# A change to a kernel

A Trainium2 kernel in Tile. Each change is traced through the code before it is run; then its result is given, and at the end why.

## The inputs

From the reference program:

~~~python
kernel_name = 'mk_gnn_preln_d1_gnn_r16_510f3c'
~~~

The reference program's inputs, by name, type and shape:

~~~text
x: float32 [6250, 128]
src: int32 [206250]
dst: int32 [206250]
L0_gnn_Wl0: float32 [256, 128]
L0_gnn_bl0: float32 [256]
L0_gnn_Wr0: float32 [256, 128]
L0_gnn_gamma0: float32 [256]
L0_gnn_beta0: float32 [256]
L0_gnn_Wl1: float32 [256, 256]
L0_gnn_bl1: float32 [256]
L0_gnn_Wr1: float32 [256, 256]
L0_gnn_gamma1: float32 [256]
L0_gnn_beta1: float32 [256]
L0_gnn_Wl2: float32 [128, 256]
L0_gnn_bl2: float32 [128]
L0_gnn_Wr2: float32 [128, 256]
~~~

## The kernel

This version passes the check below. Parts that the changes do not touch are left out, as marked.

~~~python
from contextlib import ExitStack
import concourse.bass as bass
import concourse.tile as tile
from concourse import mybir
from concourse.masks import make_identity
from concourse._compat import with_exitstack
F32 = mybir.dt.float32
I32 = mybir.dt.int32
AF = mybir.ActivationFunctionType
ALU = mybir.AluOpType
AX = mybir.AxisListType
PSUM = bass.MemoryType.PSUM
DRAM = bass.MemoryType.DRAM
P = 128
N = 6250
E = 206250
NB = (N + P - 1) // P
NP = NB * P
TAIL = N - (NB - 1) * P
EP, EC = 125, 1650
CPG = 2
GE = CPG * P
NG = (E + NB * (GE - 1)) // GE
NCH = NG * CPG
EMPTY = 255
LB = 14
EPS = 1e-5
CW = 512
assert EP * EC == E and NG % LB == 0
@with_exitstack
def general_kernel(
    ctx: ExitStack,
    tc: tile.TileContext,
    x,
# ... lines 35 to 49 left out
):
    nc = tc.nc
    const = ctx.enter_context(tc.tile_pool(name="const", bufs=1))
    dram = ctx.enter_context(tc.tile_pool(name="dram", bufs=1, space=DRAM))
    ps_tr = ctx.enter_context(tc.tile_pool(name="ps_tr", bufs=2, space=PSUM))
    ps_lin = ctx.enter_context(tc.tile_pool(name="ps_lin", bufs=3, space=PSUM))
    ps_agg = ctx.enter_context(tc.tile_pool(name="ps_agg", bufs=3, space=PSUM))
    slots = dram.tile([P * NCH, 1], I32, name="slots")
    table0 = dram.tile([NP, 128], F32, name="table0")
    table1 = dram.tile([NP, 256], F32, name="table1")
    table2 = dram.tile([NP, 128], F32, name="table2")
    slots_pc = slots.rearrange("(p c) o -> p (c o)", p=P)
    ident = const.tile([P, P], F32, name="ident")
    make_identity(nc, ident)
    ones = const.tile([P, P], F32, name="ones")
    nc.vector.memset(ones, 1.0)
    iota_i = const.tile([P, P], I32, name="iota_i")
    nc.gpsimd.iota(iota_i, pattern=[[1, P]], base=0, channel_multiplier=0)
    iota = const.tile([P, P], F32, name="iota")
    nc.vector.tensor_copy(iota, iota_i)
    part_i = const.tile([P, 1], I32, name="part_i")
    nc.gpsimd.iota(part_i, pattern=[[0, 1]], base=0, channel_multiplier=1)
    part = const.tile([P, 1], F32, name="part")
    nc.vector.tensor_copy(part, part_i)
    before = const.tile([P, P], F32, name="before")
    nc.vector.tensor_scalar(before, iota, part, None, op0=ALU.is_gt)
    idx = const.tile([P, NCH], I32, name="idx")
    words = const.tile([P, NCH], I32, name="words")
    lo = const.tile([P, NCH], F32, name="lo")
    gbin = const.tile([1, NG], I32, name="gbin")
    rcnt = const.tile([P, NB], F32, name="rcnt")
    x_sb = const.tile([P, NB, 128], F32, name="x_sb")
    hT = const.tile([P, 2, NP], F32, name="hT")
    wl0_sb = const.tile([P, 256], F32, name="wl0_sb")
    wr0_sb = const.tile([P, 256], F32, name="wr0_sb")
    wl1_sb = const.tile([P, 2, 256], F32, name="wl1_sb")
    wr1_sb = const.tile([P, 2, 256], F32, name="wr1_sb")
    w2_sb = const.tile([P, 2, 256], F32, name="w2_sb")
    vec = {}
    for name, ap in (("bl0", bl0), ("bl1", bl1), ("gamma0", gamma0), ("beta0", beta0),
                     ("gamma1", gamma1), ("beta1", beta1)):
        vec[name] = const.tile([P, 2], F32, name=f"v_{name}")
    bl2_b = const.tile([P, 128], F32, name="bl2_b")
# ... lines 93 to 105 left out
    with tc.tile_pool(name="edges", bufs=1) as ep, tc.tile_pool(name="edges2", bufs=2) as ep2:
        dst_i = ep.tile([EP, EC], I32, name="dst_i")
        src_i = ep.tile([EP, EC], I32, name="src_i")
# ... lines 109 to 113 left out
        hi_i = ep.tile([EP, EC], I32, name="hi_i")
        hi = ep.tile([EP, EC], F32, name="hi")
# ... lines 116 to 120 left out
        cnt = ep.tile([EP, NB], F32, name="cnt")
        for b in range(NB):
            eq = ep2.tile([EP, EC], F32, name="eq")
            nc.vector.tensor_scalar(eq, hi, float(b), None, op0=ALU.is_equal, op1=ALU.add,
                                    accum_out=cnt[:, b:b + 1])
        pc = ps_lin.tile([P, 512], F32, name="lin")
        nc.tensor.matmul(pc[:, :NB], ones[:EP, :], cnt, start=True, stop=True)
        total = ep.tile([P, NB], F32, name="total")
        nc.vector.tensor_copy(total, pc[:, :NB])
        pl = ps_lin.tile([P, 512], F32, name="lin")
        nc.tensor.matmul(pl[:EP, :NB], before[:EP, :EP], cnt, start=True, stop=True)
        groups_i = ep.tile([P, NB], I32, name="groups_i")
        groups = ep.tile([P, NB], F32, name="groups")
        ends = ep.tile([P, NB], F32, name="ends")
        base = ep.tile([P, NB], F32, name="base")
# ... lines 136 to 142 left out
        pos = ep.tile([EP, EC], F32, name="pos")
        for b in range(NB):
            eq = ep2.tile([EP, EC], F32, name="eq")
            rank = ep2.tile([EP, EC], F32, name="rank")
# ... lines 147 to 153 left out
        slot = ep.tile([EP, EC], I32, name="slot")
        nc.vector.tensor_copy(slot, pos)
        nc.vector.tensor_scalar(hi_i, slot, 7, None, op0=ALU.logical_shift_right)
        nc.vector.tensor_scalar(slot, slot, 127, None, op0=ALU.bitwise_and)
        nc.vector.scalar_tensor_tensor(slot, slot, float(NCH), hi_i, op0=ALU.mult, op1=ALU.add)
# ... lines 159 to 164 left out
        g_i = ep.tile([1, NG], I32, name="g_i")
        g_f = ep.tile([1, NG], F32, name="g_f")
        gb = ep.tile([1, NG], F32, name="gb")
# ... lines 168 to 173 left out
    with tc.tile_pool(name="ln", bufs=1) as lp, tc.tile_pool(name="ln3", bufs=3) as lp3:
        stats = lp.tile([P, NB, 6], F32, name="stats")
        mv = lp.tile([P, NB, 2], F32, name="mv")
        rstd = lp.tile([P, NB], F32, name="rstd")
# ... lines 178 to 183 left out
        for b0 in range(0, NB, 4):
            n = min(4, NB - b0)
            h = lp3.tile([P, 4, 128], F32, name="h")
# ... lines 187 to 192 left out
            pt = ps_tr.tile([P, 512], F32, name="tr")
# ... lines 194 to 200 left out
    work = ctx.enter_context(tc.tile_pool(name="work", bufs=2))
    ohp = ctx.enter_context(tc.tile_pool(name="ohp", bufs=8))
    def aggregate(table, f, rows, fw, acc, ahead):
        nc.vector.memset(acc, 0.0)
        pend = []
        bins = {}
        def finish(g, oh, r):
            pa = ps_agg.tile([P, 512], F32, name="agg")
            for k in range(CPG):
                nc.tensor.matmul(pa[:, :fw], oh[:, k, :], r[:, k, :fw], start=(k == 0), stop=(k == CPG - 1))
            if g not in bins:
                _, vals = nc.values_load_multi_w_load_instructions(
                    gbin[0:1, g:g + LB], engines=[mybir.EngineType.DVE], min_val=0, max_val=NB - 1,
                    skip_runtime_bounds_check_because="a count of at most NB - 1 comparisons that hold")
                bins.update(zip(range(g, g + LB), vals))
            to = acc[:, bass.ds(bins.pop(g) * fw, fw)]
            nc.vector.tensor_add(to, to, pa[:, :fw])
        for g in range(NG):
            r = rows(g)
            for k in range(CPG):
                c = g * CPG + k
                nc.gpsimd.indirect_dma_start(
                    out=r[:, k, :f], out_offset=None, in_=table,
                    in_offset=bass.IndirectOffsetOnAxis(ap=idx[:, c:c + 1], axis=0))
            oh = ohp.tile([P, CPG, P], F32, name="oh")
            nc.vector.tensor_tensor(
                oh, iota.unsqueeze(1).to_broadcast([P, CPG, P]),
                lo[:, g * CPG:(g + 1) * CPG].unsqueeze(2).to_broadcast([P, CPG, P]), op=ALU.is_equal)
            pend.append((g, oh, r))
            if len(pend) > ahead:
                finish(*pend.pop(0))
        for p in pend:
            finish(*p)
    def linear(aggs, wl, wr, hin, bias, stats):
        nk = len(hin)
        for ci, c0 in enumerate(range(0, NP, CW)):
            w = min(CW, NP - c0)
            aT = work.tile([P, 2, CW], F32, name="aT")
            for k in range(nk):
                pt = ps_tr.tile([P, 512], F32, name="tr")
                for i in range(w // P):
                    nc.tensor.transpose(pt[:, i * P:(i + 1) * P], aggs(c0 // P + i, k), ident)
                nc.scalar.copy(aT[:, k, :w], pt[:, :w])
            got = []
            for o in range(2):
                pl = ps_lin.tile([P, 512], F32, name="lin")
                for k in range(nk):
                    nc.tensor.matmul(pl[:, :w], wl[k][:, o * P:(o + 1) * P], aT[:, k, :w],
                                     start=(k == 0), stop=False)
                for k in range(nk):
                    nc.tensor.matmul(pl[:, :w], wr[k][:, o * P:(o + 1) * P], hT[:, hin[k], c0:c0 + w],
                                     start=False, stop=(k == nk - 1))
                got.append(pl)
            v = min(w, N - c0)
            for o in range(2):
                nc.scalar.activation(hT[:, o, c0:c0 + w], got[o][:, :w], AF.Identity, bias=bias[:, o:o + 1])
                nc.vector.bn_stats(stats[:, o, ci, :], hT[:, o, c0:c0 + v])
    def norm_factors(stats, gamma):
        mv = work.tile([P, 2, 2], F32, name="bmv")
        sc = work.tile([P, 2], F32, name="bsc")
        for o in range(2):
            nc.vector.bn_aggr(mv[:, o, :], stats[:, o].rearrange("p c s -> p (c s)"))
        nc.vector.tensor_scalar(sc, mv[:, :, 1], EPS, None, op0=ALU.add)
        nc.scalar.activation(sc, sc, AF.Sqrt)
        nc.vector.reciprocal(sc, sc)
        nc.vector.tensor_mul(sc, sc, gamma)
        return mv, sc
    def norm(c0, w, mv, sc, beta):
        for o in range(2):
            h = hT[:, o, c0:c0 + w]
            nc.vector.tensor_scalar(h, h, mv[:, o, 0:1], sc[:, o:o + 1], op0=ALU.subtract, op1=ALU.mult)
            nc.scalar.activation(h, h, AF.Relu, bias=beta[:, o:o + 1])
    nchunk = (NP + CW - 1) // CW
    stats0 = const.tile([P, 2, nchunk, 6], F32, name="stats0")
    stats1 = const.tile([P, 2, nchunk, 6], F32, name="stats1")
    with tc.tile_pool(name="l0", bufs=1) as l0:
        acc = l0.tile([P, NB * 129], F32, name="acc0")
        ring = [l0.tile([P, CPG, 129], F32, name=f"ring{i}") for i in range(8)]
# ... lines 279 to 287 left out
    for c0 in range(0, NP, CW):
        w = min(CW, NP - c0)
        norm(c0, w, mv, sc, vec["beta0"])
        st = work.tile([P, CW // P, 256], F32, name="st")
        for i in range(w // P):
            pt = ps_tr.tile([P, 512], F32, name="tr")
# ... lines 294 to 297 left out
    with tc.tile_pool(name="l1", bufs=1) as l1, tc.tile_pool(name="l1r", bufs=7) as l1r:
        acc = l1.tile([P, NB * 256], F32, name="acc1")
        aggregate(table1, 256, lambda g: l1r.tile([P, CPG, 256], F32, name="rows1"), 256, acc, 5)
        a3 = acc.rearrange("p (b f) -> p b f", f=256)
        nc.vector.tensor_mul(a3, a3, rcnt.unsqueeze(2).to_broadcast([P, NB, 256]))
        linear(lambda b, k: a3[:, b, k * P:(k + 1) * P], [wl1_sb[:, 0], wl1_sb[:, 1]],
               [wr1_sb[:, 0], wr1_sb[:, 1]], [0, 1], vec["bl1"], stats1)
    with tc.tile_pool(name="l2", bufs=1) as l2, tc.tile_pool(name="l2r", bufs=8) as l2r, \
            tc.tile_pool(name="fin", bufs=2) as fin:
        own = l2.tile([P, NB, 128], F32, name="own")
        mv, sc = norm_factors(stats1, vec["gamma1"])
        for c0 in range(0, NP, CW):
            w = min(CW, NP - c0)
            norm(c0, w, mv, sc, vec["beta1"])
            st = work.tile([P, CW // P, 256], F32, name="st")
            for i in range(w // P):
                pl = ps_lin.tile([P, 512], F32, name="lin")
                for k in range(2):
                    nc.tensor.matmul(pl[:, :256], hT[:, k, c0 + i * P:c0 + (i + 1) * P], w2_sb[:, k, :],
                                     start=(k == 0), stop=(k == 1))
                nc.scalar.copy(st[:, i, :128], pl[:, :128])
                nc.vector.tensor_add(own[:, c0 // P + i, :], pl[:, 128:256], bl2_b)
            nc.sync.dma_start(table2[c0:c0 + w, :].rearrange("(b p) f -> p b f", p=P), st[:, :w // P, :128])
        acc = l2.tile([P, NB * 128], F32, name="acc2")
        aggregate(table2, 128, lambda g: l2r.tile([P, CPG, 128], F32, name="rows2"), 128, acc, 5)
        a3 = acc.rearrange("p (b f) -> p b f", f=128)
        nb = 7
        for b0 in range(0, NB, nb):
            s = slice(b0, b0 + nb)
            full = [P, nb, 128]
            v = a3[:, s, :]
            nc.vector.tensor_mul(v, v, rcnt[:, s].unsqueeze(2).to_broadcast(full))
            nc.vector.tensor_add(v, v, own[:, s, :])
            m = fin.tile([P, nb], F32, name="m")
            nc.vector.tensor_reduce(m, v, AX.X, ALU.max)
            nc.vector.tensor_sub(v, v, m.unsqueeze(2).to_broadcast(full))
            e = fin.tile(full, F32, name="e")
            nc.scalar.activation(e, v, AF.Exp)
            l = fin.tile([P, nb], F32, name="l")
            nc.vector.tensor_reduce(l, e, AX.X, ALU.add)
            nc.scalar.activation(l, l, AF.Ln)
            nc.vector.tensor_sub(v, v, l.unsqueeze(2).to_broadcast(full))
            o = fin.tile(full, F32, name="o")
            nc.vector.tensor_add(o, v, x_sb[:, s, :])
            whole = min(nb, NB - 1 - b0)
            nc.sync.dma_start(out[b0 * P:(b0 + whole) * P, :].rearrange("(b p) f -> p b f", p=P), o[:, :whole, :])
            if whole < nb:
                nc.sync.dma_start(out[(NB - 1) * P:, :], o[:TAIL, whole, :])
BF16 = mybir.dt.bfloat16
F32R = mybir.dt.float32r
EA = 4
EX = 4
NE = EA + EX
SL = 60
DB = NB - EA
TW = 256
WIDTHS = [128] + [TW] * ((DB - 1) // 2)
assert sum(WIDTHS) == DB * P
TILES = [(sum(WIDTHS[:i]), w) for i, w in enumerate(WIDTHS)]
NT = len(TILES)
GROUPS = [[0]] + [[t, t + 1] for t in range(1, NT, 2)]
GW = 2 * TW
GROUP_OF = {t: (g, i * TW) for g, ts in enumerate(GROUPS) for i, t in enumerate(ts)}
WIDE = [(TILES[ts[0]][0], sum(TILES[t][1] for t in ts)) for ts in GROUPS]
NG1 = [c for c, _ in WIDE].index((DB - EX) * P)
HB = 4
NPC = (DB * P + 2 * P - 1) // (2 * P)
NC = NPC + NE
WS = 128
SR = 375
NS = E // SR
PB = 8
ZR = NP
STORES = 2
CHAINS = 2
def load_weights(nc, pool, a, names):
    w = {}
    for name in names:
        if name in ("wl0", "wr0"):
            w[name] = pool.tile([P, 256], F32, name=f"f_{name}")
            nc.sync.dma_start(w[name], a[name])
        elif name in ("wl1", "wr1", "w2"):
            w[name] = pool.tile([P, 2, 256], F32, name=f"f_{name}")
            nc.sync.dma_start(w[name], a[name].rearrange("(k p) o -> p k o", p=P))
        elif name == "bl2":
            w[name] = pool.tile([P, 128], F32, name="f_bl2")
            nc.sync.dma_start(w[name], a[name].to_broadcast([P, 128]))
        else:
            w[name] = pool.tile([P, 2], F32, name=f"f_{name}")
            nc.sync.dma_start(w[name], a[name])
    return w
def interleave(*streams):
    order = []
    for k, s in enumerate(streams):
        order += [((i + 0.5) / len(s), k, f) for i, f in enumerate(s)]
    for _, _, f in sorted(order, key=lambda o: o[:2]):
        f()
@with_exitstack
def dense_kernel(ctx: ExitStack, tc: tile.TileContext, a, flag):
    nc = tc.nc
    x, src, dst, out = a["x"], a["src"], a["dst"], a["out"]
    const = ctx.enter_context(tc.tile_pool(name="fconst", bufs=1))
    dram = ctx.enter_context(tc.tile_pool(name="fdram", bufs=1, space=DRAM))
    misc = ctx.enter_context(tc.tile_pool(name="misc", bufs=2, space=PSUM))
    packed = dram.tile([E, 1], I32, name="packed")
    h0_d = dram.tile([NP + 1, 128], F32, name="h0_d")
    h1_d = dram.tile([NP + 1, 256], F32, name="h1_d")
    h2_d = dram.tile([NP + 1, 128], F32, name="h2_d")
    rc_d = dram.tile([NPC, 256], F32, name="rc_d")
    adj_d = [dram.tile([P, NB * w], BF16, name=f"adj_d{g}") for g, (_, w) in enumerate(WIDE)]
    raw_d = [dram.tile([P, 2, NP], F32, name=f"raw{n}_d") for n in range(2)]
    ident = const.tile([P, P], F32, name="f_ident")
    ones = const.tile([P, P], F32, name="f_ones")
    d0 = const.tile([P, NC], F32, name="d0")
    cnt = const.tile([P, 2, NPC], F32, name="cnt")
    cnt_e = const.tile([P, NE], F32, name="cnt_e")
    rc_e = const.tile([P, NE], F32, name="rc_e")
    rows = const.tile([P, NE, SL], I32, name="rows")
    zero = const.tile([1, 256], F32, name="zero")
    stats = [const.tile([P, 2, NT + EA, 6], F32, name=f"f_stats{n}") for n in range(2)]
    p1 = ExitStack()
    p1c = p1.enter_context(tc.tile_pool(name="p1c", bufs=1))
    ident_b = p1c.tile([P, P], BF16, name="f_ident_b")
    lo_iota = p1c.tile([P, 128, 4], BF16, name="lo_iota")
    col_iota = p1c.tile([P, NB, 16, 2], BF16, name="col_iota")
    x0r = p1c.tile([P, NB, 2, 128], F32R, name="x0r")
    acc0 = p1c.tile([P, CHAINS, EA, 128], F32, name="acc0")
    ohp = p1.enter_context(tc.tile_pool(name="f_ohp", bufs=2))
    keyp = p1.enter_context(tc.tile_pool(name="keyp", bufs=4))
    fp1 = p1.enter_context(tc.tile_pool(name="fp1", bufs=1))
    fp2 = p1.enter_context(tc.tile_pool(name="fp2", bufs=2))
    l0 = p1.enter_context(tc.tile_pool(name="f_l0", bufs=2))
    io = p1.enter_context(tc.tile_pool(name="io0", bufs=2))
    GB = 7
    NG7 = NB // GB
    man = ExitStack()
    man.enter_context(tc.manual_schedule(engines={mybir.EngineType.DVE, mybir.EngineType.Pool, mybir.EngineType.SP, mybir.EngineType.Activation}))
    packs = ExitStack()
    pack = packs.enter_context(tc.tile_pool(name="pack", bufs=1))
    samp_i = pack.tile([1, NS], I32, name="samp_i")
    dst_i = pack.tile([EP, EC], I32, name="f_dst_i")
    src_i = pack.tile([EP, EC], I32, name="f_src_i")
    nc.scalar.dma_start(samp_i, dst.rearrange("(r c) -> c r", c=SR)[0:1, :])
    nc.sync.dma_start(dst_i, dst.rearrange("(p c) -> p c", p=EP))
    nc.sync.dma_start(src_i, src.rearrange("(p c) -> p c", p=EP))
    it = pack.tile([P, NB * 2], I32, name="f_it")
    it2 = pack.tile([P, 512], I32, name="f_it2")
    it3 = pack.tile([P, NC], I32, name="f_it3")
    nc.gpsimd.iota(it3[:, :NPC], pattern=[[2 * P, NPC]], base=0, channel_multiplier=2)
    nc.gpsimd.iota(it3[:, NPC:], pattern=[[P, NE]], base=(DB - EX) * P, channel_multiplier=1)
# ... lines 448 to 453 left out
    samp_f = pack.tile([1, NS], F32, name="samp_f")
    nc.vector.tensor_copy(samp_f, samp_i)
    samp = fp1.tile([P, NS], F32, name="samp")
    half = NS // 2
    ps = misc.tile([P, 512], F32, name="m")
    ps2 = misc.tile([P, 512], F32, name="m")
# ... lines 460 to 468 left out
    nc.vector.tensor_copy(col_iota, it.rearrange("p (h k) -> p h k", k=2).unsqueeze(2).to_broadcast([P, NB, 16, 2]))
    packs.close()
    adj1 = p1.enter_context(tc.tile_pool(name="adj1", bufs=1, reuse_waits="tile"))
    early = ExitStack()
    xtp = early.enter_context(tc.tile_pool(name="xtp", bufs=NG7))
    s1 = early.enter_context(tc.tile_pool(name="s1", bufs=1))
    xts = []
    def load_x(g):
        b0 = g * GB
        xt = xtp.tile([P, GB, 128], F32, name="f_xt")
        whole = min(GB, NB - 1 - b0)
        if whole < GB:
            nc.gpsimd.memset(xt[:, whole, :], 0.0)
        eng = nc.scalar if g < 5 else nc.sync
        eng.dma_start(xt[:, :whole, :], x[b0 * P:(b0 + whole) * P, :].rearrange("(b p) f -> p b f", p=P))
        if whole < GB:
            eng.dma_start(xt[:TAIL, whole, :], x[(NB - 1) * P:, :])
        xts.append(xt)
# ... lines 487 to 490 left out
    c1 = fp1.tile([P, NC], F32, name="c1")
    r_i = fp1.tile([P, NC], I32, name="r_i")
    c2 = fp1.tile([P, NC], F32, name="c2")
    pos = fp1.tile([P, NC], I32, name="pos")
    dh = fp1.tile([P, NC], F32, name="dh")
# ... lines 496 to 498 left out
    def count_less(q0, n, rows_of, width, counts, on_scalar):
        for q in range(q0, q0 + n):
            if on_scalar:
                junk = fp1.tile([P, NS], BF16, name="junk_s")
                nc.scalar.activation(junk[:, :width], rows_of(q), AF.Sign, bias=dh[:, q:q + 1], scale=-1.0,
                                     accum_out=counts[:, q:q + 1])
            else:
                junk = s1.tile([P, NS], BF16, name="junk")
# ... lines 507 to 511 left out
    def find_row(q0, n, on_scalar=True):
        s = slice(q0, q0 + n)
        count_less(q0, n, lambda q: samp, NS, c1, on_scalar)
        nc.vector.tensor_scalar(r_i[:, s], c1[:, s], -1.0, 0.0, op0=ALU.add, op1=ALU.max)
        for q in range(q0, q0 + n):
            g = gs[q] = fp2.tile([P, SR], I32, name="g")
            nc.gpsimd.indirect_dma_start(out=g, out_offset=None, in_=dst_rows,
                                         in_offset=bass.IndirectOffsetOnAxis(ap=r_i[:, q:q + 1], axis=0))
    wins = {}
    def find_start(q0, n, on_scalar=True):
        s = slice(q0, q0 + n)
        count_less(q0, n, lambda q: gs.pop(q), SR, c2, on_scalar)
        nc.vector.scalar_tensor_tensor(pos[:, s], r_i[:, s], float(SR), c2[:, s], op0=ALU.mult, op1=ALU.add)
        size = WS if q0 < NPC else SL
        nc.vector.tensor_scalar(pos[:, s], pos[:, s], float(E - size), None, op0=ALU.min)
        for q in range(q0, q0 + n):
            win = wins[q] = fp2.tile([P, WS], I32, name="win")
            nc.gpsimd.indirect_dma_start(out=win[:, :size], out_offset=None, in_=packed,
                                         in_offset=bass.IndirectOffsetOnAxis(ap=pos[:, q:q + 1], axis=0))
    lo_key, col_key = {}, {}
    def keys(q):
        win = wins.pop(q)
        t_i = fp1.tile([P, WS], I32, name="t_i")
        dl = fp1.tile([P, WS], F32, name="dl")
        nc.vector.tensor_scalar(t_i, win, 13, None, op0=ALU.logical_shift_right)
        nc.vector.tensor_scalar(dl, t_i, d0[:, q:q + 1], None, op0=ALU.subtract)
        for k in range(2):
            junk = fp1.tile([P, WS], BF16, name="junk3")
            nc.vector.tensor_scalar(junk, dl, float(k), None, op0=ALU.is_equal, op1=ALU.add, accum_out=cnt[:, k, q:q + 1])
        nc.vector.tensor_scalar(t_i, win, 7, 63, op0=ALU.logical_shift_right, op1=ALU.bitwise_and)
        nc.vector.tensor_scalar(win, win, 127, None, op0=ALU.bitwise_and)
        kb = fp1.tile([P, 2, WS], BF16, name="kb")
        nc.vector.scalar_tensor_tensor(kb[:, 1, :], dl, float(NB), t_i, op0=ALU.mult, op1=ALU.add)
        nc.scalar.copy(kb[:, 0, :], win)
        pt = misc.tile([P, 2, P], BF16, name="m")
        for k in range(2):
            nc.tensor.transpose(pt[:, k, :], kb[:, k, :], ident_b)
        lo_key[q] = keyp.tile([P, P], BF16, name="lo_key")
        col_key[q] = keyp.tile([P, P, 2], BF16, name="col_key")
        nc.scalar.copy(lo_key[q], pt[:, 0, :])
        nc.scalar.copy(col_key[q], pt[:, 1, :].unsqueeze(2).to_broadcast([P, P, 2]))
    def factors_of(q):
        over = fp1.tile([P, 2], F32, name="over")
        nc.vector.tensor_scalar(over, cnt[:, :, q], 1.0, None, op0=ALU.max)
        nc.vector.reciprocal(over, over)
        pt = misc.tile([P, 512], F32, name="m")
        for k in range(2):
            nc.tensor.transpose(pt[:1, k * P:(k + 1) * P], over[:, k:k + 1], ident)
        rc = fp1.tile([1, P, 2], F32, name="f_rc")
        nc.scalar.copy(rc, pt[:1, :2 * P].rearrange("q (k p) -> q p k", k=2))
        nc.sync.dma_start(rc_d[q:q + 1, :].rearrange("q (p k) -> q p k", k=2), rc)
    def rows_of_edges(q):
        e = q - NPC
        win = wins.pop(q)[:, :SL]
        t_i = fp1.tile([P, WS], I32, name="t_i")[:, :SL]
        eq = fp1.tile([P, WS], F32, name="dl")[:, :SL]
        nc.vector.tensor_scalar(t_i, win, 13, None, op0=ALU.logical_shift_right)
        nc.vector.tensor_scalar(eq, t_i, d0[:, q:q + 1], None, op0=ALU.is_equal, op1=ALU.add, accum_out=cnt_e[:, e:e + 1])
        nc.vector.tensor_scalar(win, win, 8191, None, op0=ALU.bitwise_and)
        r = fp1.tile([P, WS], F32, name="r_f")[:, :SL]
# ... lines 572 to 575 left out
    st = s1.tile([P, NB, 6], F32, name="st")
    mv = s1.tile([P, NB, 2], F32, name="mv")
    rstd = s1.tile([P, NB], F32, name="rstd")
    def moments(g):
        for i in range(GB):
            nc.vector.bn_stats(st[:, g * GB + i, :], xts[g][:, i, :])
        for i in range(GB):
            nc.vector.bn_aggr(mv[:, g * GB + i, :], st[:, g * GB + i, :])
    def factor(g0, n):
        s = slice(g0 * GB, (g0 + n) * GB)
        nc.vector.tensor_scalar(rstd[:, s], mv[:, s, 1], EPS, None, op0=ALU.add)
        nc.scalar.activation(rstd[:, s], rstd[:, s], AF.Sqrt)
        nc.vector.reciprocal(rstd[:, s], rstd[:, s])
    def scaled(g):
        for i in range(GB):
            b = g * GB + i
            nc.vector.tensor_scalar(xts[g][:, i, :], xts[g][:, i, :], mv[:, b, 0:1], rstd[:, b:b + 1],
                                    op0=ALU.subtract, op1=ALU.mult)
    def halves(g):
        nc.scalar.activation(x0r[:, g * GB:(g + 1) * GB, 0, :], xts[g], AF.Relu)
        nc.scalar.activation(xts[g], xts[g], AF.Relu)
    def rests(g):
        b = slice(g * GB, (g + 1) * GB)
        nc.vector.tensor_sub(x0r[:, b, 1, :], xts[g], x0r[:, b, 0, :])
    def keep(g):
        b0 = g * GB
        nc.sync.dma_start(h0_d[b0 * P:(b0 + GB) * P, :].rearrange("(b p) f -> p b f", p=P), xts[g])
# ... lines 603 to 627 left out
    rests(NG7 - 1)
    man.close()
    for g in range(NG7):
        keep(g)
    early.close()
    w = load_weights(nc, const, a, ("wl0", "wr0", "bl0", "bl1", "bl2", "gamma0", "beta0", "gamma1", "beta1"))
    ps = ExitStack()
    build_ps = ps.enter_context(tc.tile_pool(name="build_ps", bufs=2, space=PSUM))
    agg_ps = ps.enter_context(tc.tile_pool(name="agg_ps", bufs=2, space=PSUM))
    adj0 = p1.enter_context(tc.tile_pool(name="adj0", bufs=1, reuse_waits="tile"))
    adj = {}
    def build(t):
        c0, wd = TILES[t]
        g_of, at0 = GROUP_OF[t]
        at = adj[t] = (adj0, adj1)[(t + 1) % 2].tile([P, NB, TW], F32R, name="adj")
        def products(g, j, oh):
            q, p0 = divmod(c0 // 2 + 16 * g, P)
            if j == 0:
                lo = oh["lo"] = ohp.tile([P, 4, 128, 4], BF16, name="lo_oh")
                nc.vector.tensor_tensor(
                    lo, lo_iota.unsqueeze(1).to_broadcast([P, 4, 128, 4]),
                    lo_key[q][:, p0:p0 + 16].rearrange("p (g n) -> p g n", n=4).unsqueeze(2).to_broadcast([P, 4, 128, 4]),
                    op=ALU.is_equal)
                col = oh["col"] = ohp.tile([P, NB, 32], BF16, name="col_oh")
                nc.vector.tensor_tensor(
                    col, col_iota.rearrange("p h a b -> p h (a b)"),
                    col_key[q][:, p0:p0 + 16, :].rearrange("p a b -> p (a b)").unsqueeze(1).to_broadcast([P, NB, 32]),
                    op=ALU.is_equal)
            pb = build_ps.tile([P, 2, 512], F32, name="pb")
            for i in range(PB):
                n = j * PB + i
                k = 2 * (i % 4)
                nc.tensor.matmul(
                    pb[:, i // 4, :NB * 8].rearrange("p (h d) -> p h d", d=8)[:, :, k:k + 2],
                    oh["lo"][:, n // 4, :, n % 4], oh["col"][:, :, 2 * n:2 * n + 2], start=True, stop=True)
            d = 32 * g + 16 * j
            nc.scalar.copy(at[:, :, d:d + 16].rearrange("p h (b d) -> p b h d", b=2),
                           pb[:, :, :NB * 8].rearrange("p b (h d) -> p b h d", d=8))
        def store():
            ad = adj_d[g_of].rearrange("p (h d) -> p h d", h=NB)
            for i in range(STORES):
                h0, h1 = i * NB // STORES, (i + 1) * NB // STORES
                nc.gpsimd.dma_start(ad[:, h0:h1, at0:at0 + wd], at[:, h0:h1, :wd])
        steps = []
        for g in range(wd // 32):
            oh = {}
            steps += [lambda g=g, j=j, oh=oh: products(g, j, oh) for j in range(2)]
        return steps + [store]
    def linear(c0, wd, at, agg, wl, wr, hin, bias, n, pool):
        v = min(wd, N - c0)
        nk = len(wl)
        got = {}
        def half_of(o):
            if o == 0:
                got["raw"] = pool.tile([P, 2, GW if n else TW], F32, name="raw")
            raw = got["raw"]
            pl = misc.tile([P, 512], F32, name="m")
            for k in range(nk):
                nc.tensor.matmul(pl[:, :wd], wr[k][:, o * P:(o + 1) * P], hin[k], start=(k == 0), stop=False)
            for k in range(nk):
                nc.tensor.matmul(pl[:, :wd], wl[k][:, o * P:(o + 1) * P], agg[k], start=False, stop=(k == nk - 1))
            nc.scalar.activation(raw[:, o, :wd], pl[:, :wd], AF.Identity, bias=bias[:, o:o + 1])
            nc.vector.bn_stats(stats[n][:, o, at, :], raw[:, o, :v])
            if o == 1:
                nc.sync.dma_start(raw_d[n][:, :, c0:c0 + wd], raw[:, :, :wd])
        return [lambda o=o: half_of(o) for o in range(2)]
    def load_rc(c0, wd, pool, size):
        rc = pool.tile([P, size], F32, name="rcb")
        nc.sync.dma_start(rc[:, :wd], rc_d.rearrange("a b -> (a b)")[c0:c0 + wd].partition_broadcast(P))
        return rc
    def own_rows(c0, wd):
        hn = l0.tile([P, TW // P, 128], F32, name="hn0")
        nc.sync.dma_start(hn[:, :wd // P, :], h0_d[c0:c0 + wd, :].rearrange("(b p) f -> p b f", p=P))
        hin = l0.tile([P, TW], F32, name="hin")
        pt = misc.tile([P, 512], F32, name="m")
        for i in range(wd // P):
            nc.tensor.transpose(pt[:, i * P:(i + 1) * P], hn[:, i, :], ident)
        nc.scalar.copy(hin[:, :wd], pt[:, :wd])
        return hin
    queue = [2, 3] + list(range(NPC + EX, NC)) + list(range(4, NPC)) + list(range(NPC, NPC + EX))
    first = {q: n for n, q in enumerate(queue)}
    need = {}
    for t, (c0, wd) in enumerate(TILES):
        for q in range(c0 // 256, (c0 + wd + 255) // 256):
            need.setdefault(q, t)
    def finds():
        lags = (0, 2, 4)
        n = len(queue)
        for i in range(n + lags[-1]):
            for k, lag in enumerate(lags):
                if 0 <= i - lag < n:
                    q = queue[i - lag]
                    if k == 0:
                        yield q, k, lambda q=q: find_row(q, 1)
                    elif k == 1:
                        yield q, k, lambda q=q: find_start(q, 1)
                    elif q < NPC:
                        yield q, k, lambda q=q: (keys(q), factors_of(q))
                    else:
                        yield q, k, lambda q=q: rows_of_edges(q)
    pending = list(finds())
    def gather0(s, e):
        chain = s % CHAINS
        nc.gpsimd.indirect_dma_start(
            out=acc0[:, chain, e, :], out_offset=None, in_=h0_d,
            in_offset=bass.IndirectOffsetOnAxis(ap=rows[:, EX + e, s:s + 1], axis=0),
            compute_op=ALU.bypass if s < CHAINS else ALU.add)
    gathers = [lambda s=s, e=e: gather0(s, e) for s in range(SL) for e in range(EA)]
    G0, G1 = 3, NT - 2
    def finish_gathered(i):
        c0 = DB * P + i * TW
        nb = TW // P
        s = slice(i * nb, (i + 1) * nb)
        agg = l0.tile([P, nb, 128], F32, name="agg_e")
        nc.vector.tensor_add(agg, acc0[:, 0, s, :], acc0[:, 1, s, :])
        for j in range(nb):
            e = EX + i * nb + j
            nc.scalar.activation(agg[:, j, :], agg[:, j, :], AF.Copy, scale=rc_e[:, e:e + 1])
        pt = misc.tile([P, 512], F32, name="m")
        for j in range(nb):
            nc.tensor.transpose(pt[:, j * P:(j + 1) * P], agg[:, j, :], ident)
        ag = l0.tile([P, TW], F32, name="ag")
        nc.scalar.copy(ag, pt[:, :TW])
        hin = own_rows(c0, TW)
        for f in linear(c0, TW, NT + i, [ag], [w["wl0"]], [w["wr0"]], [hin], w["bl0"], 0, io):
            f()
    for f in build(0):
        f()
    after = []
    for t in range(NT):
        c0, wd = TILES[t]
        at = adj.pop(t)
        pa = agg_ps.tile([P, 512], F32, name="pa")
        def dense(h, pa=pa, at=at, wd=wd):
            for k in range(2):
                nc.tensor.matmul(pa[:, :wd], x0r[:, h, k, :], at[:, h, :wd],
                                 start=(h == 0 and k == 0), stop=(h == NB - 1 and k == 1))
        steps = [lambda h=h, f=dense: f(h) for h in range(NB)]
        for i, f in enumerate(after):
            steps.insert(2 + 6 * i, f)
        more = []
        last = max([i for i, (q, k, _) in enumerate(pending) if need.get(q, NT) <= t + 2], default=-1)
        quota = max(last + 1, min(len(pending), 5))
        more = [f for _, _, f in pending[:quota]]
        del pending[:quota]
        some = []
        if G0 <= t < G1:
            a0, a1 = ((t - G0 + i) * len(gathers) // (G1 - G0) for i in range(2))
            some = gathers[a0:a1]
        interleave(*(s for s in (more, some, steps, build(t + 1) if t + 1 < NT else []) if s))
        if t >= NT - 2:
            finish_gathered(t - NT + 2)
        rc = load_rc(c0, wd, l0, TW)
        hin = own_rows(c0, wd)
        ag = l0.tile([P, TW], F32, name="ag")
        after = [lambda ag=ag, pa=pa, rc=rc, wd=wd: nc.vector.tensor_mul(ag[:, :wd], pa[:, :wd], rc[:, :wd])]
        after += linear(c0, wd, t, [ag[:, :wd]], [w["wl0"]], [w["wr0"]], [hin[:, :wd]], w["bl0"], 0, io)
    assert not pending
    for f in after:
        f()
    ps.close()
    p1.close()
    late = ctx.enter_context(tc.tile_pool(name="late", bufs=1))
    w.update(load_weights(nc, late, a, ("wl1", "wr1", "w2")))
    io = ctx.enter_context(tc.tile_pool(name="io", bufs=2))
    found = late.tile([P, 8], F32, name="found")
    nc.vector.memset(found, 0.0)
    qa, ra = divmod((DB - EX) * P // 2, P)
    qb, rb = divmod(DB * P // 2, P)
    for i, (p0, p1, q0, q1) in enumerate([(0, P, 0, qa), (0, ra, qa, qa + 1), (ra, P, qa, qa + 1), (0, P, qa + 1, qb),
                                          (0, rb, qb, qb + 1)]):
        if p1 > p0 and q1 > q0:
            nc.vector.tensor_reduce(found[p0:p1, i:i + 1], cnt[p0:p1, :, q0:q1], AX.XY, ALU.add)
    nc.vector.tensor_reduce(found[:, 5:6], cnt_e[:, EX:], AX.X, ALU.add)
    nc.vector.tensor_reduce(found[:, 6:7], cnt_e[:, :EX], AX.X, ALU.add)
    pt = misc.tile([P, 512], F32, name="m")
    nc.tensor.matmul(pt[:, :8], ones, found, start=True, stop=True)
    sums = late.tile([1, 8], F32, name="sums")
    nc.scalar.copy(sums, pt[0:1, :8])
    yes = late.tile([1, 4], F32, name="yes")
    nc.vector.tensor_reduce(yes[:, 0:1], sums[:, 0:6], AX.X, ALU.add)
    nc.vector.tensor_reduce(yes[:, 1:2], sums[:, 2:5], AX.X, ALU.add)
    nc.vector.tensor_scalar(yes[:, 2:3], yes[:, 0:1], float(E), None, op0=ALU.is_equal)
    nc.vector.tensor_tensor(yes[:, 3:4], yes[:, 1:2], sums[:, 6:7], op=ALU.is_equal)
    nc.vector.tensor_mul(flag, yes[:, 2:3], yes[:, 3:4])
    def norm_factors(n, gamma, tiles):
        mv = late.tile([P, 2, 2], F32, name=f"f_bmv{n}")
        s = late.tile([P, 2], F32, name=f"f_bsc{n}")
        for o in range(2):
            nc.vector.bn_aggr(mv[:, o, :], stats[n][:, o, :tiles].rearrange("p c s -> p (c s)"))
        nc.vector.tensor_scalar(s, mv[:, :, 1], EPS, None, op0=ALU.add)
        nc.scalar.activation(s, s, AF.Sqrt)
        nc.vector.reciprocal(s, s)
        nc.vector.tensor_mul(s, s, gamma)
        return mv, s
    SB = 4
    chunks = [(b, min(SB, NB - b)) for b in range(0, NB, SB)]
    def normed(c0, wd, n, factors, beta, pool):
        mv, s = factors
        hn = pool.tile([P, 2, SB * P], F32, name="hn")
        nc.sync.dma_start(hn[:, :, :wd], raw_d[n][:, :, c0:c0 + wd])
        for o in range(2):
            nc.vector.tensor_scalar(hn[:, o, :wd], hn[:, o, :wd], mv[:, o, 0:1], s[:, o:o + 1],
                                    op0=ALU.subtract, op1=ALU.mult)
            nc.scalar.activation(hn[:, o, :wd], hn[:, o, :wd], AF.Relu, bias=beta[:, o:o + 1])
        return hn
    def aggregate(g, table, fw, pools, on_scalar):
        c0, wd = WIDE[g]
        hb = HB * GW // wd
        abf, af, acc = pools
        nf = fw // P
        pa = [acc.tile([P, 512], F32, name=f"pa{f}") for f in range(nf)]
        got = {}
        def step(h):
            if h % hb == 0:
                n = min(hb, NB - h) * wd
                ab = abf.tile([P, HB * GW], BF16, name="ab")
                nc.sync.dma_start(ab[:, :n], adj_d[g][:, h * wd:h * wd + n])
                ar = got["ar"] = af.tile([P, HB * GW], F32R, name="ar")
                if on_scalar and h // hb % on_scalar == 1:
                    nc.scalar.copy(ar[:, :n], ab[:, :n])
                else:
                    nc.vector.tensor_copy(ar[:, :n], ab[:, :n])
            i = h % hb
            for f in range(nf):
                for k in range(2):
                    nc.tensor.matmul(pa[f][:, :wd], table[:, h, k, f * P:(f + 1) * P], got["ar"][:, i * wd:(i + 1) * wd],
                                     start=(h == 0 and k == 0), stop=(h == NB - 1 and k == 1))
        return pa, [lambda h=h: step(h) for h in range(NB)]
    def gathered(e, table, fw, slots, pools, done):
        gp, ap = pools
        n = SL // slots
        got = {}
        def load(i):
            t = ap.tile([P, slots, fw], F32, name="acc_e") if i == 0 else gp.tile([P, slots, fw], F32, name="g_e")
            got[i] = t
            for k in range(slots):
                nc.gpsimd.indirect_dma_start(
                    out=t[:, k, :], out_offset=None, in_=table,
                    in_offset=bass.IndirectOffsetOnAxis(ap=rows[:, e, i * slots + k:i * slots + k + 1], axis=0))
        def add(i):
            nc.vector.tensor_add(got[0], got[0], got.pop(i))
        def end():
            t = got[0]
            m = slots
            while m > 1:
                m //= 2
                nc.vector.tensor_add(t[:, :m], t[:, :m], t[:, m:2 * m])
            done(t[:, 0, :])
        lag = 3
        steps = []
        for i in range(n + lag):
            def f(i=i):
                if i < n:
                    load(i)
                if 1 <= i - lag < n:
                    add(i - lag)
            steps.append(f)
        return steps + [end]
    def run(groups, feed, layer, lag, extra, last):
        after = []
        k = 0
        for n, g in enumerate(groups):
            pa, steps = layer["aggregate"](g)
            if n == 0:
                made = 0
                for h, f in enumerate(steps):
                    while made < NB and made < h + 1 + lag:
                        made += feed.pop(0)()
                    f()
            else:
                if n == len(groups) - 1:
                    after = after + last
                for i, f in enumerate(after):
                    steps.insert(6 + 6 * i, f)
                k1 = len(extra) if n >= len(groups) - 2 else n * len(extra) // (len(groups) - 2)
                interleave(*(s for s in (extra[k:k1], steps) if s))
                k = k1
            after = layer["finish"](g, pa)
        for f in after:
            f()
    with tc.tile_pool(name="x1p", bufs=1) as x1p, tc.tile_pool(name="abf1", bufs=3) as abf, \
            tc.tile_pool(name="af1", bufs=2) as af, tc.tile_pool(name="f_l1", bufs=2) as l1, \
            tc.tile_pool(name="hn1", bufs=2) as hnp, tc.tile_pool(name="ge1", bufs=5) as gep, \
            tc.tile_pool(name="acc1", bufs=2, space=PSUM) as acc, tc.tile_pool(name="tr1", bufs=2, space=PSUM) as tr:
        x1 = x1p.tile([P, NB, 2, 256], F32R, name="x1")
        agt = x1p.tile([P, 2, GW], F32, name="agt")
        factors = norm_factors(0, w["gamma0"], NT + EA * P // TW)
        got = {}
        def feed1(b0, m, i0):
            if i0 == 0:
                got["hn"] = normed(b0 * P, m * P, 0, factors, w["beta0"], hnp)
            hn = got["hn"]
            n = min(2, m - i0)
            b = b0 + i0
            pt = tr.tile([P, 2, 256], F32, name="tr")
            for i in range(n):
                for o in range(2):
                    nc.tensor.transpose(pt[:, i, o * P:(o + 1) * P], hn[:, o, (i0 + i) * P:(i0 + i + 1) * P], ident)
            nc.scalar.copy(x1[:, b:b + n, 0, :], pt[:, :n, :])
            kept = l1.tile([P, 2, 256], F32, name="kept")
            nc.scalar.copy(kept[:, :n, :], pt[:, :n, :])
            nc.vector.tensor_sub(x1[:, b:b + n, 1, :], kept[:, :n, :], x1[:, b:b + n, 0, :])
            nc.sync.dma_start(h1_d[b * P:(b + n) * P, :].rearrange("(b p) f -> p b f", p=P), kept[:, :n, :])
            return n
        def layer1(c0, wd, at, ag):
            hin = normed(c0, wd, 0, factors, w["beta0"], hnp)
            return linear(c0, wd, at, ag, [w["wl1"][:, k] for k in range(2)], [w["wr1"][:, k] for k in range(2)],
                          [hin[:, k, :wd] for k in range(2)], w["bl1"], 1, io)
        def finish1(g, pa):
            c0, wd = WIDE[g]
            rc = load_rc(c0, wd, l1, GW)
            ag = l1.tile([P, 2, GW], F32, name="ag1")
            for f in range(2):
                nc.vector.tensor_mul(ag[:, f, :wd], pa[f][:, :wd], rc[:, :wd])
            return layer1(c0, wd, g, [ag[:, f, :wd] for f in range(2)])
        def columns(e):
            def done(t):
                nc.scalar.activation(t, t, AF.Copy, scale=rc_e[:, e:e + 1])
                pt = misc.tile([P, 512], F32, name="m")
                for f in range(2):
                    nc.tensor.transpose(pt[:, f * P:(f + 1) * P], t[:, f * P:(f + 1) * P], ident)
                i = e % EA
                nc.scalar.copy(agt[:, :, i * P:(i + 1) * P], pt[:, :2 * P].rearrange("p (f c) -> p f c", f=2))
            return done
        extra = []
        for e in range(NE):
            extra += gathered(e, h1_d, 256, 2, (gep, l1), columns(e))
            if e % EA == EA - 1:
                def fin(i=e // EA):
                    for f in layer1((DB - EX + i * EA) * P, EA * P, NG1 + i, [agt[:, f, :] for f in range(2)]):
                        f()
                extra.append(fin)
        run(list(range(NG1 - 1, -1, -1)), [lambda b=b, m=m, i=i: feed1(b, m, i) for b, m in chunks for i in range(0, m, 2)],
            {"aggregate": lambda g: aggregate(g, x1, 256, (abf, af, acc), 0), "finish": finish1}, 6, extra, [])
    with tc.tile_pool(name="x2p", bufs=1) as x2p, tc.tile_pool(name="abf2", bufs=5) as abf, \
            tc.tile_pool(name="af2", bufs=4) as af, tc.tile_pool(name="f_l2", bufs=2) as l2, \
            tc.tile_pool(name="hn2", bufs=2) as hnp, tc.tile_pool(name="ge2", bufs=5) as gep, \
            tc.tile_pool(name="acc2", bufs=2, space=PSUM) as acc, tc.tile_pool(name="tr2", bufs=2, space=PSUM) as tr:
        x2 = x2p.tile([P, NB, 2, 128], F32R, name="x2")
        own = x2p.tile([P, NB, 128], F32, name="f_own")
        v_e = x2p.tile([P, EA, 128], F32, name="v_e")
        factors = norm_factors(1, w["gamma1"], NG1 + NE // EA)
        got = {}
        def feed2(b0, m, i0):
            if i0 == 0:
                got["hn"] = normed(b0 * P, m * P, 1, factors, w["beta1"], hnp)
            hn = got["hn"]
            n = min(2, m - i0)
            b = b0 + i0
            pt = tr.tile([P, 2, 256], F32, name="tr")
            for i in range(n):
                for k in range(2):
                    nc.tensor.matmul(pt[:, i, :], hn[:, k, (i0 + i) * P:(i0 + i + 1) * P], w["w2"][:, k, :],
                                     start=(k == 0), stop=(k == 1))
            nc.scalar.copy(x2[:, b:b + n, 0, :], pt[:, :n, :128])
            kept = l2.tile([P, 2, 128], F32, name="kept")
            nc.scalar.copy(kept[:, :n, :], pt[:, :n, :128])
            nc.vector.tensor_sub(x2[:, b:b + n, 1, :], kept[:, :n, :], x2[:, b:b + n, 0, :])
            nc.vector.tensor_add(own[:, b:b + n, :], pt[:, :n, 128:], w["bl2"].unsqueeze(1).to_broadcast([P, n, 128]))
            nc.sync.dma_start(h2_d[b * P:(b + n) * P, :].rearrange("(b p) f -> p b f", p=P), kept[:, :n, :])
            return n
        def load_own(b, nb):
            xt = l2.tile([P, GW // P, 128], F32, name="xt")
            whole = min(nb, NB - 1 - b)
            if whole < nb:
                nc.gpsimd.memset(xt[:, whole, :], 0.0)
            if whole:
                nc.sync.dma_start(xt[:, :whole, :], x[b * P:(b + whole) * P, :].rearrange("(b p) f -> p b f", p=P))
            if whole < nb:
                nc.sync.dma_start(xt[:TAIL, whole, :], x[(NB - 1) * P:, :])
            return xt
        def result(v, xt, b, nb):
            whole = min(nb, NB - 1 - b)
            full = [P, nb, 128]
            m = l2.tile([P, 4], F32, name="mx")
            nc.vector.tensor_reduce(m[:, :nb], v, AX.X, ALU.max)
            nc.vector.tensor_sub(v, v, m[:, :nb].unsqueeze(2).to_broadcast(full))
            e = l2.tile([P, GW // P, 128], F32, name="e")
            nc.scalar.activation(e[:, :nb, :], v, AF.Exp)
            l = l2.tile([P, 4], F32, name="ls")
            nc.vector.tensor_reduce(l[:, :nb], e[:, :nb, :], AX.X, ALU.add)
            nc.scalar.activation(l[:, :nb], l[:, :nb], AF.Ln)
            nc.vector.tensor_sub(v, v, l[:, :nb].unsqueeze(2).to_broadcast(full))
            nc.vector.tensor_add(xt[:, :nb, :], v, xt[:, :nb, :])
            if whole:
                nc.sync.dma_start(out[b * P:(b + whole) * P, :].rearrange("(b p) f -> p b f", p=P), xt[:, :whole, :])
            if whole < nb:
                nc.sync.dma_start(out[(NB - 1) * P:, :], xt[:TAIL, whole, :])
        def finish2(g, pa):
            c0, wd = WIDE[g]
            nb, b = wd // P, c0 // P
            rc = load_rc(c0, wd, l2, GW)
            ag = l2.tile([P, GW], F32, name="ag2")
            nc.vector.tensor_mul(ag[:, :wd], pa[0][:, :wd], rc[:, :wd])
            xt = load_own(b, nb)
            def rest():
                pt = misc.tile([P, 4, 128], F32, name="m")
                for i in range(nb):
                    nc.tensor.transpose(pt[:, i, :], ag[:, i * P:(i + 1) * P], ident)
                v = l2.tile([P, GW // P, 128], F32, name="v")[:, :nb, :]
                nc.vector.tensor_add(v, pt[:, :nb, :], own[:, b:b + nb, :])
                result(v, xt, b, nb)
            return [rest]
        def mean(e):
            def done(t):
                nc.vector.scalar_tensor_tensor(v_e[:, e - EX, :], t, rc_e[:, e:e + 1], own[:, DB - EX + e, :],
                                               op0=ALU.mult, op1=ALU.add)
            return done
        extra = []
        for e in range(EX, NE):
            extra += gathered(e, h2_d, 128, 4, (gep, l2), mean(e))
        extra.append(lambda: result(v_e, load_own(DB, EA), DB, EA))
        run(list(range(len(GROUPS) - 1, -1, -1)),
            [lambda b=b, m=m, i=i: feed2(b, m, i) for b, m in chunks for i in range(0, m, 2)],
            {"aggregate": lambda g: aggregate(g, x2, 128, (abf, af, acc), 3), "finish": finish2}, 6, extra, [])
@with_exitstack
def gnn_kernel(ctx: ExitStack, tc: tile.TileContext, a):
    nc = tc.nc
    top = ctx.enter_context(tc.tile_pool(name="top", bufs=1))
    flag = top.tile([1, 1], I32, name="flag")
    dense_kernel(tc, a, flag)
    found = nc.values_load(flag, min_val=0, max_val=1, skip_runtime_bounds_check_because="the result of a comparison")
    with tc.If(found == 0):
        b = {**a, "src": a["src"].rearrange("(p c) -> p c", p=EP), "dst": a["dst"].rearrange("(p c) -> p c", p=EP)}
        general_kernel(tc, **b)
def kernel(**inputs):
    import numpy as np
    import concourse.bacc as bacc
    from concourse.bass_utils import run_bass_kernel_spmd
    a = {k.replace("L0_gnn_", ""): np.asarray(v) for k, v in inputs.items()}
    def halves(v):
        return np.ascontiguousarray(v.reshape(2, P).T)
    arrays = {
        "x": a["x"],
        "src": a["src"],
        "dst": a["dst"],
        "wl0": a["Wl0"].T,
        "wr0": a["Wr0"].T,
        "wl1": a["Wl1"].T,
        "wr1": a["Wr1"].T,
        "w2": np.concatenate([a["Wl2"].T, a["Wr2"].T], axis=1),
        "bl0": halves(a["bl0"]),
        "bl1": halves(a["bl1"]),
        "bl2": a["bl2"].reshape(1, 128),
        "gamma0": halves(a["gamma0"]),
        "beta0": halves(a["beta0"]),
        "gamma1": halves(a["gamma1"]),
        "beta1": halves(a["beta1"]),
    }
    nc = bacc.Bacc("TRN2", target_bir_lowering=False, num_devices=1)
    ins, args = {}, {}
    for name, v in arrays.items():
        v = np.ascontiguousarray(v)
        ins[f"in_{name}"] = v
        args[name] = nc.dram_tensor(f"in_{name}", v.shape, mybir.dt.from_np(v.dtype), kind="ExternalInput").ap()
    args["out"] = nc.dram_tensor("out_h", (N, 128), F32, kind="ExternalOutput").ap()
    with tile.TileContext(nc) as tc:
        gnn_kernel(tc, args)
    r = run_bass_kernel_spmd(nc, [ins], core_ids=[0])
    return r.results[0]["out_h"]
~~~

## The check

Each version is built for the chip and then run in the instruction-level simulator with its race detector on. The run must end, and the outputs must be finite and agree with the reference within bounds. A version can fail by a data race, a semaphore race, a deadlock, NaN or inf, wrong values, a read of memory that it has not written, or a refusal by the build. The simulator fills memory that was never written with NaN and refuses most reads of bytes that still belong to an earlier tile. Tile gives a tile its slot at its first write; tiles of one tag take their slots in the order in which the code first writes them, while other ready work may be reordered; a deadlock over slots is found when the kernel is built.

## Change 1, to the kernel above

~~~diff
--- before.py
+++ after.py
@@ -370,6 +370,9 @@
 ZR = NP
 STORES = 2
 CHAINS = 2
+DVE_, POOL_, SP_, ACT_ = (getattr(mybir.EngineType, e) for e in ("DVE", "Pool", "SP", "Activation"))
+MAN1 = {POOL_}
+MAN3 = set()
 def load_weights(nc, pool, a, names):
     w = {}
     for name in names:
@@ -751,6 +754,9 @@
         hin = own_rows(c0, TW)
         for f in linear(c0, TW, NT + i, [ag], [w["wl0"]], [w["wr0"]], [hin], w["bl0"], 0, io):
             f()
+    man = ExitStack()
+    if MAN1:
+        man.enter_context(tc.manual_schedule(engines=MAN1))
     for f in build(0):
         f()
     after = []
@@ -785,6 +791,7 @@
     assert not pending
     for f in after:
         f()
+    man.close()
     ps.close()
     p1.close()
     late = ctx.enter_context(tc.tile_pool(name="late", bufs=1))
@@ -958,8 +965,12 @@
                     for f in layer1((DB - EX + i * EA) * P, EA * P, NG1 + i, [agt[:, f, :] for f in range(2)]):
                         f()
                 extra.append(fin)
+        ctx2 = ExitStack()
+        if MAN3:
+            ctx2.enter_context(tc.manual_schedule(engines=MAN3))
         run(list(range(NG1 - 1, -1, -1)), [lambda b=b, m=m, i=i: feed1(b, m, i) for b, m in chunks for i in range(0, m, 2)],
             {"aggregate": lambda g: aggregate(g, x1, 256, (abf, af, acc), 0), "finish": finish1}, 6, extra, [])
+        ctx2.close()
     with tc.tile_pool(name="x2p", bufs=1) as x2p, tc.tile_pool(name="abf2", bufs=5) as abf, \
             tc.tile_pool(name="af2", bufs=4) as af, tc.tile_pool(name="f_l2", bufs=2) as l2, \
             tc.tile_pool(name="hn2", bufs=2) as hnp, tc.tile_pool(name="ge2", bufs=5) as gep, \
@@ -1038,9 +1049,13 @@
         for e in range(EX, NE):
             extra += gathered(e, h2_d, 128, 4, (gep, l2), mean(e))
         extra.append(lambda: result(v_e, load_own(DB, EA), DB, EA))
+        ctx2 = ExitStack()
+        if MAN3:
+            ctx2.enter_context(tc.manual_schedule(engines=MAN3))
         run(list(range(len(GROUPS) - 1, -1, -1)),
             [lambda b=b, m=m, i=i: feed2(b, m, i) for b, m in chunks for i in range(0, m, 2)],
             {"aggregate": lambda g: aggregate(g, x2, 128, (abf, af, acc), 3), "finish": finish2}, 6, extra, [])
+        ctx2.close()
 @with_exitstack
 def gnn_kernel(ctx: ExitStack, tc: tile.TileContext, a):
     nc = tc.nc
~~~

### Trace

1. The diff, in order.
 - Hunk 1 adds four engine aliases, `MAN1 = {POOL_}` and `MAN3 = set()`.
 - Hunk 2 rebinds `man`, already closed once, and enters `tc.manual_schedule(engines=MAN1)` before `build(0)`. It touches no tile or shape, only the order of Pool work.
 - Hunk 3 closes it after the last `after` list, before `ps.close()` and `p1.close()`.
 - Hunks 4 and 5 wrap both `run(...)` calls in `ctx2`, which stays empty because `MAN3` is empty.

2. Names. The passing code uses `mybir.EngineType.DVE`, `.Pool`, `.SP` and `.Activation`, so each `getattr` resolves. The old `man` was closed after `rests(NG7 - 1)`, and the new ExitStack is separate. Hunks 4 and 5 emit nothing. No bytes change, so space and operand legality are untouched.

3. What is left is Pool order. Inside the region Pool issues, in code order, `find_row`'s gather into `g`, `find_start`'s gather into `win`, `gather0`, and `store()`'s two casting DMAs (F32R to BF16). Casting belongs to SWDGE, as the Trainium skill's DMA page says, so the stores must stay on Pool. The question is whether a Pool gather can wait for a slot whose release needs a later Pool store.

4. Sizes. DB = 45, NPC = 23, NE = 8, NC = 31, NT = 23. `queue` has 2 + 4 + 19 + 4 = 29 entries: n=0,1 are q 2,3; n=2..5 are q 27..30; n=6..24 are q 4..22; n=25..28 are q 23..26. `pending` has 87 steps. With lags 0, 2, 4, once i>=4, `find_start` of entry n is at 3n+1 and its `keys` at 3n+8. For q 4..22, n = q+2, so `keys(q)` is at 3q+14.

5. Steps per trip. `need[q]` = q, since tile t reads q t-1 and t. Trip 0 takes 9 steps (keys of q 2 at 8). Trip 1 takes 5, to 14. Trip 2 must reach keys(4) at 26, so it takes 13, to 27. From there 5 each: 32, 37, ... trip 11 covers 67..71, trip 12 covers 72..76, trip 13 covers 77..81. Keys run ahead of use: keys(18) is at 68 and keys(19) at 71, both in trip 11, while trip 11 only builds tile 12.

6. First trips. The `g` slots (2): gather of entry n needs g(n-2), read by `count_less` in `find_start(n-2)`, later in code but called with on_scalar True, so on ACT, which is free to move. The shown branch reads `rows_of(q)` and `dh` and waits on no later Pool work. (Part of `count_less` is left out.) The `g` gathers close here.

7. The `win` slots (2): `win` of entry n needs `win` of n-2 released, which needs `keys(n-2)`, later in code. Early, keys find free `keyp` slots, so DVE, ACT and PE proceed while Pool waits. Trip 1 has no cycle.

8. Late trips: `keyp` has bufs=4. lo_key(18) needs lo_key(14) released. Tile 15 starts at c0 = 3712, c0//2 = 1856 = 14*128+64, so its g=0..3 read `lo_key[14]`, and build(15) is the last user. Until then keys(18)'s transposed `pt`, of tag "m" in `misc` (bufs=2), cannot be copied out and holds a PSUM slot. lo_key(19) needs q 15, later still, so keys(19)'s `pt` holds the other.

9. Could the g=3 compare of build(15) run without tile 15's `adj` slot? `lo_oh` has 2 slots, so g=3 needs g=1's matmuls done. Those need `pb` slots (2), held by g=0's j=0 and j=1 until `nc.scalar.copy(at[...], pb...)`. So at(15) must be written. It is in the same one-buffer pool as at(13), because `(t + 1) % 2` agrees. at(13) is freed only after dense(13) and `store()` of tile 13, which reads it. So lo_key(14) waits on store(13).

10. What waits on `misc` meanwhile? After pt(19), the "m" tiles come in code order: factors_of(19), own_rows and linear of tile 11, then pt(20) at position 74. None gets a slot before lo_key(14) is released. So kb(20), one buffer, is not transposed, and keys(21) cannot write `kb`. Its `nc.scalar.copy(kb[:, 0, :], win)` is the last read of win(21), so win(21) stays held.

11. Which Pool instruction needs win(21)'s slot? The holders are entries 23 (q 21) and 24 (q 22); next is entry 25 (q 23), whose `find_start` is at 3*25+1 = 76. That is the fifth step of trip 12, at fraction 4.5/5 = 0.9 in `interleave`. build(13) is also run in trip 12, with 8*2+1 = 17 steps, and `store` is the last, at 16.5/17 = 0.97. So win(23)'s gather precedes store(13) in Pool's code order.

12. The circle: the win(23) gather on Pool waits on win(21); that waits on kb(20) being transposed; that on a `misc` slot; that on the copy of pt(18) into lo_key(18); that on lo_key(14); that on at(15); that on store(13); and store(13) is behind the win(23) gather on Pool. Before the change, store(13) could be scheduled ahead as ready work and nothing closed the circle.

13. Could another misc release break it? pt(18) and pt(19) both need key slots, and tiles of a tag are first written in code order, so neither copy can go first elsewhere. Could dense be another escape? dense(13) needs pa(11) released, through ag(11), which needs ag(9) read by linear(9), emitted in trip 10 before pt(19), so that side is free and only the store blocks. This count takes `manual_schedule` to mean code order on the engines named; omitted lines of `keys` do not enter, since `keys` is printed whole.

14. `gather0` reads `rows` and `h0_d`. Its q 27..30 `rows_of_edges` steps are at 14, 17, 20 and 23, in trip 2, before trip 3 begins the gathers. That closes. Accumulating gathers per chain keep their data dependencies, so no race or wrong value appears.

15. Weighing: all data edges remain, so races and values are not at stake. The single fault is the slot cycle at trip 12, independent of timing once Pool is held to code order, and the build's scheduler would meet it. The forecast is a deadlock over slots, with some doubt about the exact meaning of the manual schedule.

Verdict before the run: it deadlocks (chance of passing: 14 in 100).

### Result

The version deadlocked.

~~~text
DeadlockException: Deadlock detected!
Tile hn0_6587 (needed by I-6588, InstDMACopy from kernel.py::703) is waiting for a slot of tag 'hn0' (without tag= or offset=, a tile's tag is its name) of pool 'f_l0' (bufs=2); all of that tag's slots are held by hn0_5728, hn0_6147.
Tile rcb_7349 (needed by I-7350, InstDMACopy from kernel.py::699) is waiting for a slot of tag 'rcb' (without tag= or offset=, a tile's tag is its name) of pool 'f_l0' (bufs=2); all of that tag's slots are held by rcb_6585, rcb_6993.
Tile lo_key_5433 (needed by I-5435, InstTensorCopy from kernel.py::554) is waiting for a slot of tag 'lo_key' (without tag= or offset=, a tile's tag is its name) of pool 'keyp' (bufs=4); all of that tag's slots are held by lo_key_4387, lo_key_4643, lo_key_4908, lo_key_5168.
Tile over_5948 (needed by I-5949, InstTensorScalarPtr from kernel.py::558) is waiting for a slot of tag 'over' (without tag= or offset=, a tile's tag is its name) of pool 'fp1' (bufs=1); all of that tag's slots are held by over_5692.
Tile m_5695 (needed by I-5696, InstMatmult from kernel.py::562) is waiting for a slot of tag 'm' (without tag= or offset=, a tile's tag is its name) of pool 'misc' (bufs=2); all of that tag's slots are held by m_5430, m_5685.
Tile t_i_6453 (needed by I-6455, InstTensorScalarPtr from kernel.py::539) is waiting for a slot of tag 't_i' (without tag= or offset=, a tile's tag is its name) of pool 'fp1' (bufs=1); all of that tag's slots are held by t_i_6193.
Tile kb_6203 (needed by I-6204, InstTensorScalarPtr from kernel.py::547) is waiting for a slot of tag 'kb' (without tag= or offset=, a tile's tag is its name) of pool 'fp1' (bufs=1); all of that tag's slots are held by kb_5938.
Tile win_6116 (needed by I-6119, InstDMACopy from kernel.py::532) is waiting for a slot of tag 'win' (without tag= or offset=, a tile's tag is its name) of pool 'fp2' (bufs=2); all of that tag's slots are held by win_5599, win_5864.
[cut]
~~~

## Trying a fix

Steps 8 to 12 found it: win_6116 is win(23), lo_key_5433 is lo_key(18) behind the four `keyp` holders, and kb_6203 is keys(21). The message ends at [cut]. Keys must stop outrunning their builds; a quota of 3 needs no extra space.

~~~diff
--- before.py
+++ after.py
@@ -774,5 +774,5 @@
         more = []
         last = max([i for i, (q, k, _) in enumerate(pending) if need.get(q, NT) <= t + 2], default=-1)
-        quota = max(last + 1, min(len(pending), 5))
+        quota = max(last + 1, min(len(pending), 3))
         more = [f for _, _, f in pending[:quota]]
         del pending[:quota]
~~~

From trip 3 each trip takes three steps, so keys(q) falls in trip q-2, after build(q-3), the last reader of lo_key(q-4). Win gathers still wait on the next step, which now needs no later store. Trip 2 grows to 15 steps but finishes all four edge rows before `gather0`; trip 21 empties `pending`. Allocation stays equal. Remaining doubt is another Pool-order wait beyond the cut message. Chance of passing: 85 in 100.

The patched version passed the check.

The run confirms that a quota of 3 with Pool still in code order builds without a slot deadlock and passes; the patched version was not run on a chip. The patch cures the fault for the check and keeps the change. It gives up the growing lead of the finding steps over the builds: from q 5 on, `keys(q)` falls just one trip before the trip that runs `build(q)`. "From trip 3 each trip takes three steps" fails at the end: trip 21 takes six, trip 22 none. "Keys must stop outrunning" is too strong: more `keyp` buffers were another place to mend, untried.

## Why change 1 failed

The deciding rule is that `manual_schedule` on Pool fixes code order there, so a gather that waits for a slot also holds every later `store()`. That reading comes from the method's name and agrees with the runs. Before the change, Tile could take a ready `store()` ahead of a waiting gather, so keys that ran ahead of their builds did no harm.

On a chip. The build stops while the instructions are being ordered, so no program exists and nothing reaches a chip.

The trace in hindsight. The forecast was right. Steps 11 and 12 decided it, built on the place counts of steps 5, 10 and 11 and the holders in steps 8 to 10. A recount agrees: NT = 23, `queue` has 29 entries, `pending` has 87 steps, and trip 12 covers 72 to 76. Step 13's reading of `manual_schedule` as code order was an assumption; the deadlock fits it, and so does the patched version, which keeps Pool in that order and passes. The printed message does not show the `adj` and store edges of step 9; they come from the code. Step 6 leaned partly on `count_less`, partly left out, but nothing decisive rests on it. Step 4 gives its two place formulas without an upper end: `find_row` steps run out after entry 28, so 3n+1 fails from n=27 and 3n+8 from n=25; the places used for the circle lie before that.

To carry over. When an engine's instructions are fixed to code order, check each of its writes that waits for a slot: follow the holders of that slot, and see whether their release needs an instruction placed later on the same engine, here a store that frees a one-buffer tile.
